# A change to a kernel

A Trainium2 kernel in raw Bass. Each change is traced through the code before it is run; then its result is given, and at the end why.

## The kernel

This version passes the check below. Parts that the changes do not touch are left out, as marked.

~~~python
from contextlib import ExitStack
import concourse.bass as bass
from concourse import mybir
P = 128
F32 = mybir.dt.float32
BF16 = mybir.dt.bfloat16
I32 = mybir.dt.int32
ALU = mybir.AluOpType
ACT = mybir.ActivationFunctionType
AX = mybir.AxisListType
LN_EPS = 1e-5
GT = 4
CREDIT = 2
LEAD = 4
RING = 6
MEAN, RSTD, SCALE, TOKEN, ROW = 128, 129, 130, 131, 132
def nth(g, last=None):
    if isinstance(g, int):
        g = max(g if last is None else min(g, last), -CREDIT)
    return g + 1 + CREDIT
def attention_moe(nc, x, ctx_in, g_xattn, g_ffn, Wq, bq, Wk, bk, Wv, bv, Wr, br, W1, W2, out):
    B, S, D = x.shape
    KD = ctx_in.shape[2]
    KA = KD + 1
    E, _, F = W1.shape
    N = B * S
    TILES = N // P
    NG = TILES // GT
    FC = F // P
    FFN_TILES = (N + E * (P - 1)) // P
    REGION = N + P
    SPARE = FFN_TILES - TILES
    STATS1 = [(0, 1), (1, 2)] + [(g, g + 2) for g in range(2, NG, 2)]
    LOOPS = FFN_TILES // RING
    TW = RING + 2
    TABLE = LOOPS * RING + TW
    FIRST_GROUPS, FIRST_LOOPS = NG - 3, 2
    FIRST_TILES = FIRST_LOOPS * RING
    LATER = TABLE - FIRST_TILES
    assert FIRST_GROUPS * GT * P - E * (P - 1) > (FIRST_TILES - 1) * P
    assert D == P and S == 64 and KD == 64 and GT * P == 512 and NG % 2 == 0 and NG > LEAD and F == 512
    assert (E - 1) * REGION // P < 256
    assert ROW == D + 4 and SPARE < E
    scratch = nc.dram_tensor("scratch", (E * REGION + SPARE * P, ROW), F32, kind="Internal").ap()
    x_tok = x.rearrange("b s d -> (b s) d").rearrange("(t p) d -> p t d", p=P)
    ctx_tok = ctx_in.rearrange("b s d -> (b s) d").rearrange("(t p) d -> p t d", p=P)
    out_tok = out.rearrange("b s d -> (b s) d")
    with ExitStack() as stack:
        def sb(name, shape, dt=F32):
            return stack.enter_context(nc.sbuf_tensor(name, shape, dt))
        def sem(name):
            return stack.enter_context(nc.semaphore(name))
# ... lines 53 to 66 left out
        before = sb("before", [P, P], BF16)
# ... lines 68 to 70 left out
        region_part = sb("region_part", [P, GT, E], BF16)
        region_of = sb("region_of", [1, E])
# ... lines 73 to 111 left out
        pad_rows = sb("pad_rows", [P, ROW])
        multiples = sb("multiples", [1, E, TILES + 1])
        tile_no = sb("tile_no", [1, LATER, E])
        tile_row = sb("tile_row", [1, LATER])
        ones_e = sb("ones_e", [1, E])
        expert = sb("expert", [1, LATER])
        weights_at = sb("weights_at", [1, TABLE], I32)
        tile_at = sb("tile_at", [1, TABLE], I32)
# ... lines 120 to 127 left out
        end_capped = sb("end_capped", [1, E + 1])
        taken = sb("taken", [1, E + 1])
        taken_step = sb("taken_step", [1, E])
        region_step = sb("region_step", [1, E])
        later_row = sb("later_row", [1, LATER])
        counts = sb("counts", [1, E])
        pad_at = sb("pad_at", [1, E], I32)
        full = sb("full", [1, E, TILES])
        n_tiles = sb("n_tiles", [1, E])
        left = sb("left", [1, E])
        end_tile = sb("end_tile", [1, E])
        passed = sb("passed", [1, LATER, E])
        row_step = sb("row_step", [1, E])
        moved = sb("moved", [1, LATER, E])
        moved_rows = sb("moved_rows", [1, LATER])
        tok = [sb(f"tok_{i}", [P, ROW]) for i in range(RING + FIRST_TILES)]
# ... lines 144 to 147 left out
        bank_xT = stack.enter_context(nc.psum_tensor("bank_xT", [P, 512], F32))
        bank_r = stack.enter_context(nc.psum_tensor("bank_r", [P, 512], F32))
        bank_q = stack.enter_context(nc.psum_tensor("bank_q", [P, 512], F32))
        bank_s = stack.enter_context(nc.psum_tensor("bank_s", [P, 512], F32))
        bank_p = stack.enter_context(nc.psum_tensor("bank_p", [P, 512], F32))
        bank_m = stack.enter_context(nc.psum_tensor("bank_m", [P, 512], F32))
        banks_o = stack.enter_context(nc.psum_tensor("banks_o", [P, 2, 512], F32))
        s_ps = bank_s[:, 0:GT * S].rearrange("p (t k) -> p t k", t=GT)
        lg_ps = bank_r[:, 0:GT * E].rearrange("p (t e) -> p t e", t=GT)
        pf_ps = bank_r[:, GT * E:2 * GT * E].rearrange("p (t e) -> p t e", t=GT)
        last_lg_ps = bank_s[:, 0:GT * E].rearrange("p (t e) -> p t e", t=GT)
        first_cnt_ps, cnt_ps = bank_q[:, 0:E], bank_s[:, 0:E]
        o_ps = banks_o[:, :, 0:2 * (D + 1)].rearrange("p b (t c) -> p b t c", c=D + 1)
        wT_ps, wkT_ps = bank_p[:, 0:D], bank_p[:, D:D + KA]
        wqk_ps, bqk_ps, wr_mean_ps = bank_m[:, 0:KA], bank_m[0:KA, KA:KA + 1], bank_r[:, 0:E]
        tT_ps = [bank_xT[:, 0:P], bank_m[:, 0:P]]
        h_ps = [bank_q, bank_p]
        y_ps = [banks_o[:, 0, 0:D], banks_o[:, 1, 0:D]]
# ... lines 166 to 175 left out
        def stages(*names):
            return [sem(n) for n in names]
# ... lines 178 to 187 left out
        first_scattered, scattered = sem("first_scattered"), sem("scattered")
        bn1, bn2, aggregated, max_done, sums_done, scaled_done, routing, recip_done, place_done = (
            sem("bn1"), sem("bn2"), sem("aggregated"), sem("max_done"), sem("sums_done"), sem("scaled_done"),
            sem("routing"), sem("recip_done"), sem("place_done"))
        ROUTING = 7
        eps1, pow1 = sem("eps1"), sem("pow1")
        wait_over, spare_written = sem("wait_over"), sem("spare_written")
        first_counts_done, first_table_ready = sem("first_counts_done"), sem("first_table_ready")
        counts_done, counts_copied, pad_at_ready, table_step, table_ready, pads_written = (
            sem("counts_done"), sem("counts_copied"), sem("pad_at_ready"), sem("table_step"),
            sem("table_ready"), sem("pads_written"))
        pads_ready = sem("pads_ready")
        tok_in = [sem(f"tok_in{i}") for i in range(RING + FIRST_TILES)]
        tok_out = [sem(f"tok_out{i}") for i in range(RING + FIRST_TILES)]
        ffn_dve = tokn_ready, toknT_copied, y_added = stages("tokn_ready", "toknT_copied", "y_added")
        ffn_pe = toknT_done, h_done, y_done = stages("toknT_done", "h_done", "y_done")
        gelu_done, w1_copied = sem("gelu_done"), sem("w1_copied")
        def steps(eng, body, tail):
            for k in range(LEAD):
                body(k, k // 2, k % 2)
            with eng.Fori(LEAD // 2, NG // 2) as i:
                for u in (0, 1):
                    body(i * 2 + u, i, u)
            body(NG, NG // 2, 0)
            tail()
        def x_of(g, t):
            return x_all[:, bass.ds(g * (GT * D) + t * D, D)]
        def live(k, lag):
            return not isinstance(k, int) or 0 <= k - lag < NG
        def tiles(eng, body, iteration=None):
            for j in range(FIRST_TILES):
                if iteration and j % RING == 0:
                    iteration(j // RING)
                body(j, j // RING, j % RING)
            with eng.Fori(FIRST_LOOPS, LOOPS) as i:
                if iteration:
                    iteration(i)
                for u in range(RING):
                    body(i * RING + u, i, u)
            if iteration:
                iteration(LOOPS)
            for j in range(LOOPS * RING, FFN_TILES):
                body(j, LOOPS, j % RING)
        def is_first(i):
            return isinstance(i, int) and i < FIRST_LOOPS
        def slot(i, u):
            return RING + i * RING + u if is_first(i) else u
        def uses(i):
            return 1 if is_first(i) else i - (FIRST_LOOPS - 1)
        def give_credit(eng, sems):
            for s in sems:
                eng.sem_inc(s, CREDIT)
        def wait_apart(eng, s, count):
            eng.wait_ge(s, count)
            eng.sem_inc(wait_over, 1)
        block = stack.enter_context(nc.Block())
        @block.sync
        def _(sp):
            def load_x(i):
                g0, g1 = STATS1[i]
                sp.dma_start(x_all[:, g0 * GT * D:g1 * GT * D].rearrange("p (t d) -> p t d", d=D),
                             x_tok[:, g0 * GT:g1 * GT, :]).then_inc(x_in[i], 16)
            def load_ctx(g, p):
                sp.dma_start(ctx_sb[p][:, :, 0:KD], ctx_tok[:, bass.ds(g * GT, GT), :]).then_inc(ctx_in_sem[p], 16)
            def load_expert(e):
                sp.dma_start(w1_sb[:, bass.ds(e * F, F)], W1.rearrange("e p f -> p e f")[:, bass.ds(e, 1), :]
                             .rearrange("p a f -> p (a f)")).then_inc(expert_w_in, 16)
                sp.dma_start(w2_sb[:, bass.ds(e * F, F)].rearrange("p (c d) -> p c d", d=D),
                             W2.rearrange("e (c p) d -> p (e c) d", p=P)[:, bass.ds(e * FC, FC), :]
                             ).then_inc(expert_w_in, 16)
# ... lines 258 to 278 left out
                for u in (0, 1):
                    g = i * 2 + u
                    sp.wait_ge(mix_done, nth(g - 2))
                    load_ctx(g, u)
                    load_expert(g + (E - NG))
            sp.wait_ge(pads_ready, 1)
            sp.dma_start(scratch[E * REGION:E * REGION + SPARE * P, :].rearrange("(t p) c -> p t c", p=P),
                         pad_rows[:].unsqueeze(1).broadcast_to([P, SPARE, ROW])).then_inc(spare_written, 16)
            at_regs = [sp.alloc_register(f"tile{m}") for m in range(RING)]
            def load_tiles(i, n, again):
                sp.reg_load(at_regs[0:n], tile_at[0:1, bass.ds(i * RING, n)])
                for u, r in enumerate(at_regs[0:n]):
                    at = sp.snap(r, min_val=0, max_val=E * REGION + (SPARE - 1) * P)
                    if again:
                        sp.wait_ge(tok_out[u], uses(i) * 16 - 16)
                    sp.dma_start(tok[slot(i, u)][:], scratch[bass.ds(at, P), :]).then_inc(tok_in[slot(i, u)], 16)
            sp.wait_ge(first_table_ready, 1)
            sp.wait_ge(first_scattered, 16 * GT * FIRST_GROUPS)
            for i in range(FIRST_LOOPS):
                load_tiles(i, RING, False)
            sp.wait_ge(pad_at_ready, 1)
            pad_regs = [sp.alloc_register(f"pad{e}") for e in range(E)]
            sp.reg_load(pad_regs, pad_at[0:1, :])
            for e, reg in enumerate(pad_regs):
                at = sp.snap(reg, min_val=e * REGION, max_val=e * REGION + N)
                sp.dma_start(scratch[bass.ds(at, P), :], pad_rows[:]).then_inc(pads_written, 16)
            sp.wait_ge(table_ready, 1)
            sp.wait_ge(scattered, 16 * GT * (NG - FIRST_GROUPS))
            sp.wait_ge(spare_written, 16)
            sp.wait_ge(pads_written, 16 * E)
            load_tiles(FIRST_LOOPS, RING, False)
            with sp.Fori(FIRST_LOOPS + 1, LOOPS) as i:
                load_tiles(i, RING, True)
            load_tiles(LOOPS, FFN_TILES - LOOPS * RING, True)
            for u in range(RING):
                sp.wait_ge(tok_out[u], 16 * (LOOPS - FIRST_LOOPS + (u < FFN_TILES - LOOPS * RING)))
            for j in range(FIRST_TILES):
                sp.wait_ge(tok_out[RING + j], 16)
        @block.gpsimd
        def _(pool):
# ... lines 319 to 328 left out
            def norm1(i):
                g0, g1 = STATS1[i]
                mean, var = (mv1[:, g0 * GT:g1 * GT, c:c + 1] for c in (0, 1))
                pool.wait_ge(ln1_stats, i + 1)
                nc.gpsimd.tensor_scalar(var, var, LN_EPS, None, ALU.add).then_inc(eps1, 1)
                nc.gpsimd.tensor_scalar(mean, mean, -1.0, None, ALU.mult)
                pool.wait_ge(eps1, i + 1)
                nc.gpsimd.tensor_tensor(var, var, minus_half[:, 0:(g1 - g0) * GT].unsqueeze(2), ALU.pow
                                        ).then_inc(pow1, 1)
                pool.wait_ge(pow1, i + 1)
                nc.gpsimd.tensor_tensor(mean, mean, var, ALU.mult).then_inc(norm1_ready, 1)
            nc.gpsimd.memset(probs[0][:], 0.0)
            nc.gpsimd.memset(probs[1][:], 0.0).then_inc(consts_ready, 1)
            pool.wait_ge(zeroed, 2)
            nc.gpsimd.affine_select(out=before[:], in_=before[:], compare_op=ALU.is_ge, fill=1.0, base=0,
                                    pattern=[[-1, P]], channel_multiplier=1)
            nc.gpsimd.memset(ones_b[:], 1.0)
            nc.gpsimd.memset(so_far[0][:], 0.0)
            nc.gpsimd.iota(region_part[:], [[0, GT], [REGION // P, E]], base=0, channel_multiplier=0,
                           allow_small_or_imprecise_dtypes=True)
            nc.gpsimd.iota(first_wins[:], [[0, GT], [-1, E]], base=E, channel_multiplier=0,
                           allow_small_or_imprecise_dtypes=True).then_inc(consts_ready, 1)
            norm1(0)
            norm1(1)
            nc.gpsimd.iota(rows[:, :, TOKEN:ROW].bitcast(I32), [[P, TILES]], base=0, channel_multiplier=1
                           ).then_inc(ids_ready, 1)
            nc.gpsimd.memset(pad_rows[:, 0:TOKEN], 0.0)
            nc.gpsimd.iota(pad_rows[:, TOKEN:ROW].bitcast(I32), [[0, 1]], base=N,
                           channel_multiplier=0).then_inc(pads_ready, 1)
            norm1(2)
            nc.gpsimd.iota(multiples[:], [[0, E], [P, TILES + 1]], base=0, channel_multiplier=0,
                           allow_small_or_imprecise_dtypes=True)
            norm1(3)
            nc.gpsimd.iota(tile_no[:], [[1, LATER], [0, E]], base=0, channel_multiplier=0,
                           allow_small_or_imprecise_dtypes=True)
            norm1(4)
            nc.gpsimd.iota(tile_row[:], [[P, LATER]], base=0, channel_multiplier=0,
                           allow_small_or_imprecise_dtypes=True)
            nc.gpsimd.iota(region_of[:], [[REGION, E]], base=0, channel_multiplier=0,
                           allow_small_or_imprecise_dtypes=True)
            nc.gpsimd.memset(first_end[:, 0:1], 0.0)
            nc.gpsimd.memset(taken[:, E:E + 1], 0.0)
            nc.gpsimd.memset(ones_e[:], 1.0).then_inc(table_consts, 1)
            def norm2(g):
                mean, var = mv2[g % 2][:, :, 0:1], mv2[g % 2][:, :, 1:2]
                rstd = rows[:, g * GT:(g + 1) * GT, RSTD:SCALE]
                pool.wait_ge(aggregated, g + 1)
                nc.gpsimd.tensor_copy(rows[:, g * GT:(g + 1) * GT, MEAN:RSTD], mean)
                pool.wait_ge(ln2_stats, nth(g))
                nc.gpsimd.tensor_tensor(rstd, var, minus_half[:, 0:GT].unsqueeze(2), ALU.pow).then_inc(rstd2_ready, 1)
            def scatter_rows(g, tiles):
                pool.wait_ge(placed, nth(g))
                for t in tiles:
                    nc.gpsimd.indirect_dma_start(
                        out=scratch, out_offset=bass.IndirectOffsetOnAxis(ap=row_at[:, g * GT + t:g * GT + t + 1], axis=0),
                        in_=rows[:, g * GT + t, :], in_offset=None
                        ).then_inc(first_scattered if g < FIRST_GROUPS else scattered, 16)
            pool.wait_ge(ids_ready, 1)
            norm2(0)
# ... lines 388 to 393 left out
            pool.wait_ge(rstd2_ready, nth(NG - 1))
            scatter_rows(NG - 2, range(GT))
            scatter_rows(NG - 1, range(GT))
            def scatter_tile(j, i, u):
                wait_apart(pool, y_added, nth(j))
                v = slot(i, u)
                nc.gpsimd.indirect_dma_start(
                    out=out_tok, out_offset=bass.IndirectOffsetOnAxis(ap=tok[v][:, TOKEN:ROW].bitcast(I32), axis=0),
                    in_=tok[v][:, 0:D], in_offset=None, bounds_check=N - 1, oob_is_err=False).then_inc(tok_out[v], 16)
            tiles(pool, scatter_tile)
        @block.scalar
        def _(act):
            give_credit(act, by_act)
            act.sem_inc(gelu_done, CREDIT)
# ... lines 408 to 411 left out
            def experts_of(i, n=TW):
                act.reg_load(w_regs[0:n], weights_at[0:1, bass.ds(i * RING, n)])
                w_at[:] = [act.snap(r, min_val=0, max_val=(E - 1) * F) for r in w_regs[0:n]]
            def copy_w1(u):
                nc.scalar.copy(w1_now[u % 2][:], w1_sb[:, bass.ds(w_at[u], F)]).then_inc(w1_copied, 1)
            def evacuate(dst, src, filled, freed, copied, g):
                act.wait_ge(filled, nth(g))
                act.wait_ge(freed, nth(g - 2))
                nc.scalar.copy(dst, src).then_inc(copied, 1)
            def normalise1(g, p):
                last_range = max(i for i, (g0, g1) in enumerate(STATS1) if not isinstance(g, int) or g0 <= g)
                act.wait_ge(norm1_ready, last_range + 1)
                act.wait_ge(xnT_done, nth(g - 2))
                mv_flat = mv1[:].rearrange("p t c -> p (t c)")
                for t in range(GT):
                    def stat(c):
                        return mv_flat[:, bass.ds(g * (GT * 2) + (t * 2 + c), 1)]
                    last = nc.scalar.activation(xn[p][:, t, :], x_of(g, t), ACT.Identity, bias=stat(0), scale=stat(1))
                last.then_inc(xn_ready, 1)
            def copy_qT(g, p):
                act.wait_ge(qT_done, nth(g))
                act.wait_ge(scores_done, nth(g - 2))
                nc.scalar.activation(qT[p][:], bank_q[0:KA, :], ACT.Identity, bias=bqk_sb[:, 0:1]
                                     ).then_inc(qT_copied, 1)
            def copy_probsT(g, p):
                evacuate(probsT[p][:], bank_p[:], probsT_done, mix_done, probsT_copied, g)
            def copy_mixT(g, p):
                evacuate(mixT[p][:], bank_m[0:KA, :], mix_done, attn_done, mixT_copied, g)
            def copy_x2T(g, p):
                evacuate(x2T[p][:], bank_p[:], x2T_done, logits_done, x2T_copied, g)
            def exp_scores(g, p):
                act.wait_ge(shifted_ready, nth(g))
                act.wait_ge(probsT_done, nth(g - 2))
                nc.scalar.activation(probs[p][0:S, :, 0:S], shifted[p][0:S], ACT.Exp)
                nc.scalar.activation(probs[p][S:P, :, S:P], shifted[p][S:P], ACT.Exp).then_inc(probs_ready, 1)
            def exp_logits(g, exp_neg):
                act.wait_ge(logits_ready, nth(g))
                nc.scalar.activation(exp_neg[:], logits[:], ACT.Exp, scale=-1.0).then_inc(exp_ready, 1)
# ... lines 450 to 486 left out
            def gelu(j, i, u):
                act.wait_ge(h_done, nth(j))
                act.wait_ge(y_done, nth(j - 2))
                nc.scalar.activation(hT[u % 2][:], h_ps[u % 2][:], ACT.Gelu).then_inc(gelu_done, 1)
                if isinstance(j, int) and j == FIRST_TILES - 3:
                    act.wait_ge(table_ready, 1)
                    experts_of(FIRST_LOOPS - 1)
                if not isinstance(j, int) or j + 2 < FFN_TILES:
                    copy_w1(u + 2)
            def look_up_experts(i):
                if not isinstance(i, int) or i > 0:
                    experts_of(i, RING if isinstance(i, int) and i == FIRST_LOOPS - 1 else TW)
            tiles(act, gelu, iteration=look_up_experts)
        @block.vector
        def _(dve):
            give_credit(dve, by_dve)
            give_credit(dve, ffn_dve)
            def fold_weights():
                dve.wait_ge(wT_ready, 1)
                nc.vector.tensor_copy(wqT_sb[:], wT_ps)
                nc.vector.tensor_copy(wkT_sb[:], wkT_ps).then_inc(wT_copied, 1)
                dve.wait_ge(folded, 1)
                nc.vector.tensor_copy(wqk_sb[:], wqk_ps).then_inc(folded_copied, 1)
                nc.vector.tensor_copy(bqk_sb[:], bqk_ps).then_inc(folded_copied, 1)
            def scale_weights():
                dve.wait_ge(value_w_in, 32)
                dve.wait_ge(gates_ready, 1)
                nc.vector.tensor_scalar(wvg_sb[:, 0:D], wv_sb[:], tanh_gates[0:KA, 0:1], None, ALU.mult)
                nc.vector.memset(wvg_sb[0:KD, D:D + 1], 0.0)
                nc.vector.memset(wvg_sb[KD:KA, D:D + 1], 1.0).then_inc(wv_ready, 1)
                dve.wait_ge(route_w_in, 32)
                dve.wait_ge(wr_mean_done, 1)
                nc.vector.tensor_tensor(wr_centred[:], wr_sb[:], wr_mean_ps, ALU.subtract).then_inc(wr_ready, 1)
            def layer_stats1(i):
                g0, g1 = STATS1[i]
                dve.wait_ge(x_in[i], 16)
                for t in range(g0 * GT, g1 * GT):
                    last = nc.vector.bn_stats(stats1[:, t, :], x_of(0, t))
                last.then_inc(bn1, 1)
                dve.wait_ge(bn1, i + 1)
                for t in range(g0 * GT, g1 * GT):
                    last = nc.vector.bn_aggr(mv1[:, t, :], stats1[:, t, :])
                last.then_inc(ln1_stats, 1)
            def softmax_shift(g, p):
                dve.wait_ge(scores_done, nth(g))
                nc.vector.tensor_reduce(rowmax[:], s_ps, AX.X, ALU.max).then_inc(max_done, 1)
                dve.wait_ge(max_done, g + 1)
                dve.wait_ge(probs_ready, nth(g - 2))
                nc.vector.tensor_tensor(shifted[p][:], s_ps, rowmax[:].unsqueeze(2).broadcast_to([P, GT, S]),
                                        ALU.subtract).then_inc(shifted_ready, 1)
            def layer_stats2(g, p):
                dve.wait_ge(x2_ready, nth(g))
                for t in range(GT):
                    last = nc.vector.bn_stats(stats2[:, t, :], x2[p][:, t, :])
                last.then_inc(bn2, 1)
            def aggregate_stats2(g, p):
                wait_apart(dve, bn2, g + 1)
                wait_apart(dve, rstd2_ready, nth(g - 2))
                for t in range(GT):
                    last = nc.vector.bn_aggr(mv2[p][:, t, :], stats2[:, t, :])
                last.then_inc(aggregated, 1)
                dve.wait_ge(aggregated, g + 1)
                nc.vector.tensor_scalar(mv2[p][:, :, 1:2], mv2[p][:, :, 1:2], LN_EPS, None, ALU.add
                                        ).then_inc(ln2_stats, 1)
                nc.vector.tensor_copy(rows[:, bass.ds(g * GT, GT), 0:D], x2[p][:])
            def column(g, c):
                return rows[:, bass.ds(g * GT, GT), c:c + 1]
            def route_logits(g, lg_ps=lg_ps):
                wide = [P, GT, E]
                dve.wait_ge(logits_done, nth(g))
                dve.wait_ge(rstd2_ready, nth(g))
                nc.vector.tensor_tensor(scaled[:], lg_ps, column(g, RSTD).broadcast_to(wide), ALU.mult
                                        ).then_inc(scaled_done, 1)
                dve.wait_ge(scaled_done, g + 1)
                dve.wait_ge(exp_ready, nth(g - 1))
                nc.vector.tensor_tensor(logits[:], scaled[:], br_sb[:].unsqueeze(1).broadcast_to(wide), ALU.add
                                        ).then_inc(logits_ready, 1)
            def residual_and_choose(k, u, adds, chooses, copies=(), exp_neg=exp_neg):
                r, g, p = k - 2, k - 3, 1 - u
                wide = [P, GT, E]
                def residual(t):
                    if adds:
                        last = nc.vector.scalar_tensor_tensor(
                            out=x2[u][:, t, :], in0=o_ps[:, t // 2, t % 2, 0:D],
                            scalar=inv_sum[:, t // 2, t % 2, :], in1=x_of(r, t), op0=ALU.mult, op1=ALU.add)
                        if t == GT - 1:
                            last.then_inc(x2_ready, 1)
                    elif t >= GT - len(copies):
                        j = copies[t - GT]
                        copy_transposed(j, j % 2)
                if chooses:
                    dve.wait_ge(exp_ready, nth(g))
                    nc.vector.tensor_scalar(one_plus[:], exp_neg[:], 1.0, None, ALU.add).then_inc(routing, 1)
                    dve.wait_ge(routing, g * ROUTING + 1)
                    nc.vector.tensor_reduce(least[:], one_plus[:], AX.X, ALU.min).then_inc(routing, 1)
                if adds:
                    dve.wait_ge(attn_done, nth(r))
# ... lines 584 to 592 left out
                if chooses:
                    dve.wait_ge(routing, g * ROUTING + 3)
                    nc.vector.tensor_tensor(rank_max[:], is_max[:], first_wins[:], ALU.mult).then_inc(routing, 1)
                residual(1)
                if chooses:
                    dve.wait_ge(routing, g * ROUTING + 4)
                    nc.vector.tensor_reduce(best[:], rank_max[:], AX.X, ALU.max).then_inc(routing, 1)
                residual(2)
                if chooses:
# ... lines 602 to 616 left out
            def place_rows(g, p):
                dve.wait_ge(prefix_done, nth(g))
                nc.vector.tensor_tensor(place_of[:], pf_ps, onehot[p][:], ALU.mult).then_inc(place_done, 1)
                dve.wait_ge(place_done, g + 1)
                with nc.allow_low_precision(reason="whole numbers below 2**24 are exact"):
                    nc.vector.tensor_reduce(row_at[:, bass.ds(g * GT, GT)], place_of[:], AX.X, ALU.add
                                            ).then_inc(placed, 1)
            def body(k, i, u):
                v = 1 - u
# ... lines 626 to 638 left out
            def tail():
# ... lines 640 to 656 left out
                place_rows(NG - 2, 0)
                residual_and_choose(NG + 2, 0, False, True, exp_neg=exp_neg_last)
                copy_transposed(3, 1)
                normalise_tile(4, 0, 4)
                count_taken_tiles()
                dve.wait_ge(counts_done, 1)
                nc.vector.tensor_copy(counts[:], cnt_ps[0:1, :]).then_inc(counts_copied, 1)
                dve.wait_ge(counts_copied, 1)
                nc.vector.tensor_tensor(pad_at[:], counts[:], region_of[:], ALU.add).then_inc(pad_at_ready, 1)
                place_rows(NG - 1, 1)
            table = [0]
            def link(ins):
                table[0] += 1
                ins.then_inc(table_step, 1)
                dve.wait_ge(table_step, table[0])
            def find_first_tiles():
                deep = [1, FIRST_TILES, E]
                dve.wait_ge(table_consts, 1)
                dve.wait_ge(first_counts_done, 1)
                link(nc.vector.tensor_copy(first_counts[:], first_cnt_ps[0:1, :]))
                link(nc.vector.tensor_tensor(first_full[:], first_counts[:].unsqueeze(2).broadcast_to([1, E, FIRST_TILES]),
                                             multiples[:, :, 1:FIRST_TILES + 1], ALU.is_ge))
                link(nc.vector.tensor_reduce(first_n[:], first_full[:], AX.X, ALU.add))
                link(nc.vector.tensor_tensor_scan(first_end[:, 1:E + 1], ones_e[:], first_n[:], 0.0,
                                                  ALU.mult, ALU.add))
                link(nc.vector.tensor_tensor(first_passed[:], first_end[:, 1:E + 1].unsqueeze(1).broadcast_to(deep),
                                             tile_no[:, 0:FIRST_TILES, :], ALU.is_le))
# ... lines 684 to 695 left out
            def count_taken_tiles():
                link(nc.vector.tensor_scalar(end_capped[:], first_end[:], float(FIRST_TILES), None, ALU.min))
                link(nc.vector.tensor_tensor(taken[:, 0:E], end_capped[:, 1:E + 1], end_capped[:, 0:E],
                                             ALU.subtract))
                nc.vector.scalar_tensor_tensor(out=later_row[:], in0=taken[:, 0:1].broadcast_to([1, LATER]),
                                               scalar=float(P), in1=tile_row[:], op0=ALU.mult, op1=ALU.add)
                link(nc.vector.tensor_tensor(taken_step[:], taken[:, 1:E + 1], taken[:, 0:E], ALU.subtract))
                link(nc.vector.tensor_scalar(region_step[:], taken_step[:], float(P), float(REGION),
                                             ALU.mult, ALU.add))
            def find_later_tiles():
                link(nc.vector.tensor_tensor(full[:], counts[:].unsqueeze(2).broadcast_to([1, E, TILES]),
                                             multiples[:, :, 0:TILES], ALU.is_gt))
                link(nc.vector.tensor_reduce(n_tiles[:], full[:], AX.X, ALU.add))
            def sum_tiles():
                link(nc.vector.tensor_tensor(left[:], n_tiles[:], taken[:, 0:E], ALU.subtract))
                nc.vector.scalar_tensor_tensor(out=row_step[:], in0=left[:], scalar=float(-P), in1=region_step[:],
                                               op0=ALU.mult, op1=ALU.add)
                link(nc.vector.tensor_tensor_scan(end_tile[:], ones_e[:], left[:], 0.0, ALU.mult, ALU.add))
            def pass_experts():
                deep = [1, LATER, E]
                link(nc.vector.tensor_tensor(passed[:], end_tile[:].unsqueeze(1).broadcast_to(deep), tile_no[:],
                                             ALU.is_le))
                link(nc.vector.tensor_tensor(moved[:], passed[:], row_step[:].unsqueeze(1).broadcast_to(deep),
                                             ALU.mult))
            def place_later_tiles():
                nc.vector.tensor_reduce(moved_rows[:], moved[:], AX.X, ALU.add)
                link(nc.vector.tensor_reduce(expert[:], passed[:], AX.X, ALU.add))
                nc.vector.tensor_tensor(tile_at[:, FIRST_TILES:TABLE], moved_rows[:], later_row[:], ALU.add)
                nc.vector.tensor_scalar(weights_at[:, FIRST_TILES:TABLE], expert[:], float(E - 1), float(F), ALU.min,
                                        ALU.mult).then_inc(table_ready, 1)
            LATER_TABLE = (find_later_tiles, sum_tiles, pass_experts, place_later_tiles)
            def normalise_tile(j, i, u):
                v = slot(i, u)
                dve.wait_ge(tok_in[v], uses(i) * 16)
                dve.wait_ge(toknT_done, nth(j - 2))
                nc.vector.tensor_scalar(tokn[u % 2][:], tok[v][:, 0:D], tok[v][:, MEAN:RSTD], tok[v][:, RSTD:SCALE],
                                        ALU.subtract, ALU.mult).then_inc(tokn_ready, 1)
            def copy_transposed(j, u):
                dve.wait_ge(toknT_done, nth(j))
                dve.wait_ge(h_done, nth(j - 2))
                nc.vector.tensor_copy(toknT[u % 2][:], tT_ps[u % 2]).then_inc(toknT_copied, 1)
            def residual2(j, i, u):
                tile = tok[slot(i, u)]
                dve.wait_ge(y_done, nth(j))
                nc.vector.scalar_tensor_tensor(out=tile[:, 0:D], in0=y_ps[u % 2], scalar=tile[:, SCALE:TOKEN],
                                               in1=tile[:, 0:D], op0=ALU.mult, op1=ALU.add).then_inc(y_added, 1)
            def tile(j, i, u):
                if not isinstance(j, int) or 2 <= j and j + 2 < FFN_TILES:
                    copy_transposed(j + 2, u + 2)
                    if not isinstance(j, int) or j + 3 < FFN_TILES:
                        normalise_tile(j + 3, i + (u + 3) // RING, (u + 3) % RING)
                if isinstance(j, int) and 2 <= j < 2 + len(LATER_TABLE):
                    LATER_TABLE[j - 2]()
                residual2(j, i, u)
            layer_stats1(0)
            fold_weights()
            layer_stats1(1)
            scale_weights()
            layer_stats1(2)
            dve.wait_ge(consts_ready, 3)
            steps(dve, body, tail)
            tiles(dve, tile)
        @block.tensor
        def _(pe):
            give_credit(pe, by_pe)
            give_credit(pe, ffn_pe)
            def keep_busy(n):
                for _ in range(n):
                    nc.tensor.matmul(bank_s[:], ident[:], probs[0][:], start=True, stop=True)
# ... lines 765 to 768 left out
            nc.tensor.transpose(wT_ps, wq_sb[:], ident[:])
            nc.tensor.transpose(wkT_ps, wk_sb[:], ident[0:KA, 0:KA]).then_inc(wT_ready, 1)
            pe.wait_ge(wT_copied, 1)
            nc.tensor.matmul(wqk_ps, wqT_sb[:], wkT_sb[:], start=True, stop=True)
            nc.tensor.matmul(bqk_ps, wkT_sb[:], bq_col[:], start=True, stop=True).then_inc(folded, 1)
            keep_busy(1)
            pe.wait_ge(route_w_in, 32)
            pe.wait_ge(zeroed, 2)
            nc.tensor.matmul(wr_mean_ps, averaging[:], wr_sb[:], start=True, stop=True).then_inc(wr_mean_done, 1)
            def transposes(dst, src, done):
                for t in range(GT):
                    last = nc.tensor.transpose(dst[:, t * P:(t + 1) * P], src[t], ident[:])
                last.then_inc(done, 1)
            def scores(g, p):
                pe.wait_ge(qT_copied, nth(g))
                pe.wait_ge(ctxT_copied, nth(g))
                pe.wait_ge(shifted_ready, nth(g - 1))
                for t in range(GT):
                    for b in range(2):
                        cols = slice(t * P + b * S, t * P + b * S + S)
                        last = nc.tensor.matmul(s_ps[b * S:b * S + S, t, :], qT[p][:, cols], ctxT[p][:, cols],
                                                start=True, stop=True)
                last.then_inc(scores_done, 1)
            def prefix(g, p):
                pe.wait_ge(onehot_ready, nth(g))
                pe.wait_ge(placed, nth(g - 1))
                pe.wait_ge(consts_ready, 3)
                nc.tensor.matmul(pf_ps, before[:], onehot[p][:], start=True, stop=False)
                for t in range(GT - 1):
                    nc.tensor.matmul(pf_ps[:, t + 1:GT, :], ones_b[:],
                                     onehot[p][:, t:t + 1, :].broadcast_to([P, GT - 1 - t, E]),
                                     start=False, stop=False)
                nc.tensor.matmul(pf_ps, ones_b[:], region_part[:], start=False, stop=False)
                nc.tensor.matmul(pf_ps, ones_b[:], so_far[p][:].unsqueeze(1).broadcast_to([P, GT, E]),
                                 start=False, stop=True).then_inc(prefix_done, 1)
            def transpose_probs(g, p):
                pe.wait_ge(probs_ready, nth(g))
                pe.wait_ge(x2T_copied, nth(g - 2))
                transposes(bank_p, [probs[p][:, t, :] for t in range(GT)], probsT_done)
            def transpose_x2(g, p):
                pe.wait_ge(x2_ready, nth(g))
                pe.wait_ge(probsT_copied, nth(g + 1, NG - 1))
                pe.wait_ge(x2T_copied, nth(g - 1))
                transposes(bank_p, [x2[p][:, t, :] for t in range(GT)], x2T_done)
            def mix(g, p):
                pe.wait_ge(probsT_copied, nth(g))
                pe.wait_ge(mixT_copied, nth(g - 1))
                for t in range(GT):
                    last = nc.tensor.matmul(bank_m[0:KA, t * P:(t + 1) * P], ctx_sb[p][:, t, :],
                                            probsT[p][:, t * P:(t + 1) * P], start=True, stop=True)
                last.then_inc(mix_done, 1)
            def attend(g, p):
                pe.wait_ge(mixT_copied, nth(g))
                pe.wait_ge(x2_ready, nth(g - 1))
                for t in range(GT):
                    last = nc.tensor.matmul(o_ps[:, t // 2, t % 2, :], mixT[p][:, t * P:(t + 1) * P], wvg_sb[:],
                                            start=True, stop=True)
                last.then_inc(attn_done, 1)
            def route(g, p, lg_ps):
                pe.wait_ge(x2T_copied, nth(g))
                for t in range(GT):
                    last = nc.tensor.matmul(lg_ps[:, t, :], x2T[p][:, t * P:(t + 1) * P], wr_centred[:],
                                            start=(t == 0), stop=(t == GT - 1))
                last.then_inc(logits_done, 1)
            def body(k, i, u):
# ... lines 834 to 840 left out
                if live(k, 1):
                    pe.wait_ge(xnT_copied, nth(k - 1))
                    pe.wait_ge(qT_copied, nth(k - 2))
                    nc.tensor.matmul(bank_q[0:KA, :], wqk_sb[:], xnT[v][:], start=True, stop=True).then_inc(qT_done, 1)
                    pe.wait_ge(ctx_in_sem[v], (i + u) * 16)
                    transposes(bank_xT[0:KA, :], [ctx_sb[v][:, t, :] for t in range(GT)], ctxT_done)
# ... lines 847 to 856 left out
                if live(k, 3):
                    pe.wait_ge(placed, nth(k - 4))
                    route(k - 3, v, lg_ps)
                if isinstance(k, int) and k == 2:
# ... lines 861 to 863 left out
            def transpose_tile(j, u):
                pe.wait_ge(tokn_ready, nth(j))
                pe.wait_ge(toknT_copied, nth(j - 2))
                nc.tensor.transpose(tT_ps[u % 2], tokn[u % 2][:], ident[:]).then_inc(toknT_done, 1)
            def up(j, u):
                pe.wait_ge(toknT_copied, nth(j))
                pe.wait_ge(w1_copied, j + 1)
                pe.wait_ge(gelu_done, nth(j - 2))
                for c in range(FC):
                    last = nc.tensor.matmul(h_ps[u % 2][:, c * P:(c + 1) * P], w1_now[u % 2][:, c * P:(c + 1) * P],
                                            toknT[u % 2][:], start=True, stop=True)
                last.then_inc(h_done, 1)
            def tail():
# ... lines 877 to 884 left out
                attend(NG - 1, 1)
                pe.wait_ge(placed, nth(NG - 3))
                route(NG - 2, 0, lg_ps)
                transpose_x2(NG - 1, 1)
# ... lines 889 to 896 left out
            def end_routing():
                pe.wait_ge(onehot_ready, nth(NG - 1))
                pe.wait_ge(logits_ready, nth(NG - 1))
                nc.tensor.matmul(cnt_ps, ones_b[:], so_far[NG % 2][:], start=True, stop=True).then_inc(counts_done, 1)
                prefix(NG - 1, 1)
            steps(pe, body, tail)
            w_regs = [pe.alloc_register(f"w{m}") for m in range(RING)]
            w_at = []
            def experts_of(i):
                pe.reg_load(w_regs, weights_at[0:1, bass.ds(i * RING, RING)])
                w_at[:] = [pe.snap(r, min_val=0, max_val=(E - 1) * F) for r in w_regs]
            def down(j, u, at):
                pe.wait_ge(gelu_done, nth(j))
                pe.wait_ge(y_added, nth(j - 2))
                for c in range(FC):
                    last = nc.tensor.matmul(y_ps[u % 2], hT[u % 2][:, c * P:(c + 1) * P],
                                            w2_sb[:, bass.ds(at + c * D, D)], start=(c == 0), stop=(c == FC - 1))
                last.then_inc(y_done, 1)
            pe.wait_ge(expert_w_in, 16 * 2 * E)
            pe.wait_ge(first_table_ready, 1)
            def tile(j, i, u):
                if not isinstance(j, int) or 1 <= j and j + 2 < FFN_TILES:
                    transpose_tile(j + 2, u)
                if not isinstance(j, int) or 1 <= j and j + 1 < FFN_TILES:
                    up(j + 1, u + 1)
                if isinstance(j, int) and j == 1:
                    end_routing()
                down(j, u, w_at[u])
                if isinstance(j, int) and j == FIRST_TILES - 1:
                    pe.wait_ge(table_ready, 1)
            tiles(pe, tile, iteration=experts_of)
_INS = ["x", "ctx_512", "g_xattn", "g_ffn", "L0_xattn_Wq", "L0_xattn_bq", "L0_xattn_Wk", "L0_xattn_bk",
        "L0_xattn_Wv", "L0_xattn_bv", "L0_ffn_Wr", "L0_ffn_br", "L0_ffn_W1", "L0_ffn_W2"]
def kernel(**inputs):
    import numpy as _np
    import concourse.bacc as _bacc
    from concourse import mybir as _mybir
# ... lines 934 to 936 left out
    for name in _INS:
        a = _np.ascontiguousarray(inputs[name])
        arrays[f"in_{name}_dram"] = a
        args.append(nc.dram_tensor(f"in_{name}_dram", a.shape, _mybir.dt.from_np(a.dtype), kind="ExternalInput").ap())
    shape = _np.shape(inputs["x"])
    args.append(nc.dram_tensor("out_0_dram", shape, _mybir.dt.float32, kind="ExternalOutput").ap())
# ... lines 943 to 946 left out
~~~

## The check

Each version is built for the chip and then run in the instruction-level simulator with its race detector on. The run must end, and the outputs must be finite and agree with the reference within bounds. A version can fail by a data race, a semaphore race, a deadlock, NaN or inf, wrong values, a read of memory that it has not written, or a refusal by the build. The simulator fills memory that was never written with NaN and refuses most reads of bytes that still belong to an earlier tile.

## Change 1, to the kernel above

~~~diff
--- before.py
+++ after.py
@@ -29,7 +29,6 @@
     FC = F // P
     FFN_TILES = (N + E * (P - 1)) // P
     REGION = N + P
-    SPARE = FFN_TILES - TILES
     STATS1 = [(0, 1), (1, 2)] + [(g, g + 2) for g in range(2, NG, 2)]
     LOOPS = FFN_TILES // RING
     TW = RING + 2
@@ -39,9 +38,9 @@
     LATER = TABLE - FIRST_TILES
     assert FIRST_GROUPS * GT * P - E * (P - 1) > (FIRST_TILES - 1) * P
     assert D == P and S == 64 and KD == 64 and GT * P == 512 and NG % 2 == 0 and NG > LEAD and F == 512
-    assert (E - 1) * REGION // P < 256
-    assert ROW == D + 4 and SPARE < E
-    scratch = nc.dram_tensor("scratch", (E * REGION + SPARE * P, ROW), F32, kind="Internal").ap()
+    assert (E - 1) * REGION // P + 1 < 256
+    assert ROW == D + 4
+    scratch = nc.dram_tensor("scratch", (E * REGION, ROW), F32, kind="Internal").ap()
     x_tok = x.rearrange("b s d -> (b s) d").rearrange("(t p) d -> p t d", p=P)
     ctx_tok = ctx_in.rearrange("b s d -> (b s) d").rearrange("(t p) d -> p t d", p=P)
     out_tok = out.rearrange("b s d -> (b s) d")
@@ -131,7 +130,17 @@
         region_step = sb("region_step", [1, E])
         later_row = sb("later_row", [1, LATER])
         counts = sb("counts", [1, E])
-        pad_at = sb("pad_at", [1, E], I32)
+        last_at = sb("last_at", [1, E + 1])
+        last_step = sb("last_step", [1, E])
+        last_moved = sb("last_moved", [1, LATER, E])
+        last_row = sb("last_row", [1, LATER])
+        unshifted = sb("unshifted", [1, LATER])
+        starts = sb("starts", [1, LATER])
+        repeats = sb("repeats", [1, LATER])
+        ones_row = sb("ones_row", [1, P])
+        row_no = sb("row_no", [P, 1])
+        skip = sb("skip", [P, LATER])
+        token_at = sb("token_at", [P, LATER], I32)
         full = sb("full", [1, E, TILES])
         n_tiles = sb("n_tiles", [1, E])
         left = sb("left", [1, E])
@@ -156,7 +165,7 @@
         lg_ps = bank_r[:, 0:GT * E].rearrange("p (t e) -> p t e", t=GT)
         pf_ps = bank_r[:, GT * E:2 * GT * E].rearrange("p (t e) -> p t e", t=GT)
         last_lg_ps = bank_s[:, 0:GT * E].rearrange("p (t e) -> p t e", t=GT)
-        first_cnt_ps, cnt_ps = bank_q[:, 0:E], bank_s[:, 0:E]
+        first_cnt_ps, cnt_ps, repeats_ps = bank_q[:, 0:E], bank_s[:, 0:E], bank_r[:, 0:LATER]
         o_ps = banks_o[:, :, 0:2 * (D + 1)].rearrange("p b (t c) -> p b t c", c=D + 1)
         wT_ps, wkT_ps = bank_p[:, 0:D], bank_p[:, D:D + KA]
         wqk_ps, bqk_ps, wr_mean_ps = bank_m[:, 0:KA], bank_m[0:KA, KA:KA + 1], bank_r[:, 0:E]
@@ -191,11 +200,10 @@
             sem("routing"), sem("recip_done"), sem("place_done"))
         ROUTING = 7
         eps1, pow1 = sem("eps1"), sem("pow1")
-        wait_over, spare_written = sem("wait_over"), sem("spare_written")
+        wait_over, guards_written = sem("wait_over"), sem("guards_written")
         first_counts_done, first_table_ready = sem("first_counts_done"), sem("first_table_ready")
-        counts_done, counts_copied, pad_at_ready, table_step, table_ready, pads_written = (
-            sem("counts_done"), sem("counts_copied"), sem("pad_at_ready"), sem("table_step"),
-            sem("table_ready"), sem("pads_written"))
+        counts_done, table_step, table_ready = sem("counts_done"), sem("table_step"), sem("table_ready")
+        repeats_done, skip_ready = sem("repeats_done"), sem("skip_ready")
         pads_ready = sem("pads_ready")
         tok_in = [sem(f"tok_in{i}") for i in range(RING + FIRST_TILES)]
         tok_out = [sem(f"tok_out{i}") for i in range(RING + FIRST_TILES)]
@@ -282,13 +290,13 @@
                     load_ctx(g, u)
                     load_expert(g + (E - NG))
             sp.wait_ge(pads_ready, 1)
-            sp.dma_start(scratch[E * REGION:E * REGION + SPARE * P, :].rearrange("(t p) c -> p t c", p=P),
-                         pad_rows[:].unsqueeze(1).broadcast_to([P, SPARE, ROW])).then_inc(spare_written, 16)
+            sp.dma_start(scratch.rearrange("(e r) c -> r e c", r=REGION)[0:P, :, :],
+                         pad_rows[:].unsqueeze(1).broadcast_to([P, E, ROW])).then_inc(guards_written, 16)
             at_regs = [sp.alloc_register(f"tile{m}") for m in range(RING)]
             def load_tiles(i, n, again):
                 sp.reg_load(at_regs[0:n], tile_at[0:1, bass.ds(i * RING, n)])
                 for u, r in enumerate(at_regs[0:n]):
-                    at = sp.snap(r, min_val=0, max_val=E * REGION + (SPARE - 1) * P)
+                    at = sp.snap(r, min_val=0, max_val=E * REGION - P)
                     if again:
                         sp.wait_ge(tok_out[u], uses(i) * 16 - 16)
                     sp.dma_start(tok[slot(i, u)][:], scratch[bass.ds(at, P), :]).then_inc(tok_in[slot(i, u)], 16)
@@ -296,16 +304,9 @@
             sp.wait_ge(first_scattered, 16 * GT * FIRST_GROUPS)
             for i in range(FIRST_LOOPS):
                 load_tiles(i, RING, False)
-            sp.wait_ge(pad_at_ready, 1)
-            pad_regs = [sp.alloc_register(f"pad{e}") for e in range(E)]
-            sp.reg_load(pad_regs, pad_at[0:1, :])
-            for e, reg in enumerate(pad_regs):
-                at = sp.snap(reg, min_val=e * REGION, max_val=e * REGION + N)
-                sp.dma_start(scratch[bass.ds(at, P), :], pad_rows[:]).then_inc(pads_written, 16)
             sp.wait_ge(table_ready, 1)
             sp.wait_ge(scattered, 16 * GT * (NG - FIRST_GROUPS))
-            sp.wait_ge(spare_written, 16)
-            sp.wait_ge(pads_written, 16 * E)
+            sp.wait_ge(guards_written, 16)
             load_tiles(FIRST_LOOPS, RING, False)
             with sp.Fori(FIRST_LOOPS + 1, LOOPS) as i:
                 load_tiles(i, RING, True)
@@ -344,7 +345,7 @@
                                     pattern=[[-1, P]], channel_multiplier=1)
             nc.gpsimd.memset(ones_b[:], 1.0)
             nc.gpsimd.memset(so_far[0][:], 0.0)
-            nc.gpsimd.iota(region_part[:], [[0, GT], [REGION // P, E]], base=0, channel_multiplier=0,
+            nc.gpsimd.iota(region_part[:], [[0, GT], [REGION // P, E]], base=1, channel_multiplier=0,
                            allow_small_or_imprecise_dtypes=True)
             nc.gpsimd.iota(first_wins[:], [[0, GT], [-1, E]], base=E, channel_multiplier=0,
                            allow_small_or_imprecise_dtypes=True).then_inc(consts_ready, 1)
@@ -362,12 +363,15 @@
             nc.gpsimd.iota(tile_no[:], [[1, LATER], [0, E]], base=0, channel_multiplier=0,
                            allow_small_or_imprecise_dtypes=True)
             norm1(4)
-            nc.gpsimd.iota(tile_row[:], [[P, LATER]], base=0, channel_multiplier=0,
+            nc.gpsimd.iota(tile_row[:], [[P, LATER]], base=P, channel_multiplier=0,
                            allow_small_or_imprecise_dtypes=True)
             nc.gpsimd.iota(region_of[:], [[REGION, E]], base=0, channel_multiplier=0,
                            allow_small_or_imprecise_dtypes=True)
             nc.gpsimd.memset(first_end[:, 0:1], 0.0)
             nc.gpsimd.memset(taken[:, E:E + 1], 0.0)
+            nc.gpsimd.memset(last_at[:, E:E + 1], 0.0)
+            nc.gpsimd.memset(ones_row[:], 1.0)
+            nc.gpsimd.iota(row_no[:], [[0, 1]], base=0, channel_multiplier=1, allow_small_or_imprecise_dtypes=True)
             nc.gpsimd.memset(ones_e[:], 1.0).then_inc(table_consts, 1)
             def norm2(g):
                 mean, var = mv2[g % 2][:, :, 0:1], mv2[g % 2][:, :, 1:2]
@@ -397,8 +401,9 @@
             def scatter_tile(j, i, u):
                 wait_apart(pool, y_added, nth(j))
                 v = slot(i, u)
+                at = tok[v][:, TOKEN:ROW].bitcast(I32) if is_first(i) else token_at[:, u:u + 1]
                 nc.gpsimd.indirect_dma_start(
-                    out=out_tok, out_offset=bass.IndirectOffsetOnAxis(ap=tok[v][:, TOKEN:ROW].bitcast(I32), axis=0),
+                    out=out_tok, out_offset=bass.IndirectOffsetOnAxis(ap=at, axis=0),
                     in_=tok[v][:, 0:D], in_offset=None, bounds_check=N - 1, oob_is_err=False).then_inc(tok_out[v], 16)
             tiles(pool, scatter_tile)
         @block.scalar
@@ -660,9 +665,9 @@
                 normalise_tile(4, 0, 4)
                 count_taken_tiles()
                 dve.wait_ge(counts_done, 1)
-                nc.vector.tensor_copy(counts[:], cnt_ps[0:1, :]).then_inc(counts_copied, 1)
-                dve.wait_ge(counts_copied, 1)
-                nc.vector.tensor_tensor(pad_at[:], counts[:], region_of[:], ALU.add).then_inc(pad_at_ready, 1)
+                link(nc.vector.tensor_copy(counts[:], cnt_ps[0:1, :]))
+                link(nc.vector.tensor_tensor(last_at[:, 0:E], counts[:], region_of[:], ALU.add))
+                nc.vector.tensor_tensor(last_step[:], last_at[:, 1:E + 1], last_at[:, 0:E], ALU.subtract)
                 place_rows(NG - 1, 1)
             table = [0]
             def link(ins):
@@ -715,12 +720,18 @@
                 deep = [1, LATER, E]
                 link(nc.vector.tensor_tensor(passed[:], end_tile[:].unsqueeze(1).broadcast_to(deep), tile_no[:],
                                              ALU.is_le))
+                nc.vector.tensor_tensor(last_moved[:], passed[:], last_step[:].unsqueeze(1).broadcast_to(deep), ALU.mult)
                 link(nc.vector.tensor_tensor(moved[:], passed[:], row_step[:].unsqueeze(1).broadcast_to(deep),
                                              ALU.mult))
             def place_later_tiles():
-                nc.vector.tensor_reduce(moved_rows[:], moved[:], AX.X, ALU.add)
-                link(nc.vector.tensor_reduce(expert[:], passed[:], AX.X, ALU.add))
-                nc.vector.tensor_tensor(tile_at[:, FIRST_TILES:TABLE], moved_rows[:], later_row[:], ALU.add)
+                nc.vector.tensor_reduce(last_row[:], last_moved[:], AX.X, ALU.add)
+                link(nc.vector.tensor_reduce(moved_rows[:], moved[:], AX.X, ALU.add))
+                nc.vector.tensor_reduce(expert[:], passed[:], AX.X, ALU.add)
+                link(nc.vector.tensor_tensor(unshifted[:], moved_rows[:], later_row[:], ALU.add))
+                link(nc.vector.scalar_tensor_tensor(out=starts[:], in0=last_row[:], scalar=last_at[:, 0:1],
+                                                    in1=unshifted[:], op0=ALU.add, op1=ALU.min))
+                nc.vector.tensor_copy(tile_at[:, FIRST_TILES:TABLE], starts[:])
+                nc.vector.tensor_tensor(repeats[:], unshifted[:], starts[:], ALU.subtract)
                 nc.vector.tensor_scalar(weights_at[:, FIRST_TILES:TABLE], expert[:], float(E - 1), float(F), ALU.min,
                                         ALU.mult).then_inc(table_ready, 1)
             LATER_TABLE = (find_later_tiles, sum_tiles, pass_experts, place_later_tiles)
@@ -734,8 +745,18 @@
                 dve.wait_ge(toknT_done, nth(j))
                 dve.wait_ge(h_done, nth(j - 2))
                 nc.vector.tensor_copy(toknT[u % 2][:], tT_ps[u % 2]).then_inc(toknT_copied, 1)
+            def find_repeats():
+                dve.wait_ge(repeats_done, 1)
+                nc.vector.tensor_scalar(skip[:], repeats_ps, row_no[:], float(N), ALU.is_gt, ALU.mult
+                                        ).then_inc(skip_ready, 1)
+                dve.wait_ge(skip_ready, 1)
             def residual2(j, i, u):
                 tile = tok[slot(i, u)]
+                if not is_first(i):
+                    v = slot(i, u)
+                    dve.wait_ge(tok_in[v], uses(i) * 16)
+                    nc.vector.tensor_tensor(token_at[:, u:u + 1], tile[:, TOKEN:ROW].bitcast(I32),
+                                            skip[:, bass.ds(j - FIRST_TILES, 1)], ALU.max)
                 dve.wait_ge(y_done, nth(j))
                 nc.vector.scalar_tensor_tensor(out=tile[:, 0:D], in0=y_ps[u % 2], scalar=tile[:, SCALE:TOKEN],
                                                in1=tile[:, 0:D], op0=ALU.mult, op1=ALU.add).then_inc(y_added, 1)
@@ -747,6 +768,8 @@
                 if isinstance(j, int) and 2 <= j < 2 + len(LATER_TABLE):
                     LATER_TABLE[j - 2]()
                 residual2(j, i, u)
+                if isinstance(j, int) and j == FIRST_TILES - 1:
+                    find_repeats()
             layer_stats1(0)
             fold_weights()
             layer_stats1(1)
@@ -924,6 +947,9 @@
                 down(j, u, w_at[u])
                 if isinstance(j, int) and j == FIRST_TILES - 1:
                     pe.wait_ge(table_ready, 1)
+                    pe.wait_ge(placed, nth(NG - 1))
+                    nc.tensor.matmul(repeats_ps, ones_row[:], repeats[:], start=True, stop=True
+                                     ).then_inc(repeats_done, 1)
             tiles(pe, tile, iteration=experts_of)
 _INS = ["x", "ctx_512", "g_xattn", "g_ffn", "L0_xattn_Wq", "L0_xattn_bq", "L0_xattn_Wk", "L0_xattn_bk",
         "L0_xattn_Wv", "L0_xattn_bv", "L0_ffn_Wr", "L0_ffn_br", "L0_ffn_W1", "L0_ffn_W2"]
~~~

### Trace

1. Hunks in order.
   - Constants: `SPARE` goes, the bf16 assert gains `+ 1`, and `scratch` shrinks to `E * REGION` rows.
   - SBUF: `pad_at` goes. In come `last_at`, `last_step`, `last_moved`, `last_row`, `unshifted`, `starts`, `repeats`, `ones_row`, `row_no`, `skip`, `token_at`.
   - PSUM: `repeats_ps = bank_r[:, 0:LATER]`.
   - Semaphores: `spare_written`, `counts_copied`, `pad_at_ready`, `pads_written` go. `guards_written`, `repeats_done`, `skip_ready` come.
   - SP: one guard DMA over the first P rows of each region; the dynamic pad writes go.
   - Pool: `region_part` gets base 1 and `tile_row` base P; three more constants; offsets come from `token_at` for later tiles.
   - DVE: `last_at` and `last_step` in the tail, start and repeat tables, `find_repeats`, a `token_at` write in `residual2`.
   - PE: a `placed` wait and a K=1 matmul after j = FIRST_TILES - 1.

2. Sizes. `norm1(0)` to `norm1(4)` match five ranges (0,1),(1,2),(2,4),(4,6),(6,8), so NG=8, TILES=32, N=4096, REGION=4224. With E=8: FFN_TILES = 5112//128 = 39, LOOPS=6, TABLE=44, FIRST_TILES=12, LATER=32. The assert gives 7*33+1 = 232 < 256, so `region_part` is exact in bf16. New SBUF is about 2.4 KiB per partition (`last_moved` 1024 B, `ones_row` 512 B, four rows of 128 B, `skip` and `token_at` 128 B each). The large buffers (`rows` about 17 KB, `tok` 18*528 B, `x_all` and the weights 16 KB each) leave ample room.

3. Layout. The ones matmul over `region_part` adds 128*(33e+1) = e*4224+128, so rows of expert e start after 128 guard rows. With all 4096 tokens on one expert the last row is e*4224+4223, inside the region. The guard DMA covers e*4224 to e*4224+127, with shapes [128, 8, 132] on both sides. No scatter address meets a guard row, so the two need no order.

4. Can a later tile read an unwritten row? For tile k of an expert with count c, `unshifted` is e*4224+128+128k and the other `min` operand is `last_at[e]` = e*4224+c. A full tile keeps its start. A last tile starts at e*4224+c and ends exactly after the last token. With c=50, k=0 it reads 78 guard rows and 50 tokens. SP waits `scattered`, the earlier `first_scattered`, and `guards_written` before `load_tiles(FIRST_LOOPS, ...)`. Every row is written.

5. Are repeated rows stored twice? `repeats` = 128(k+1)-c, between 0 and 127 for a last tile, and 0 for a full one. Rows with `repeats > row_no` get N through `is_gt, mult`. `ALU.max` with the token makes the offset N, dropped by `bounds_check=N - 1`. For c=50 rows 0 to 77 are dropped. Exactly the guard rows and the already handled rows go.

6. Spare tiles past all experts: all `passed` are 1, and `last_at[0]` plus the steps sums to `last_at[E]`, memset to 0. `unshifted` = 128+128m+8*4224-128*sum(left) is positive because m >= sum(left). So `starts` is 0 (finite guards), `repeats` is huge, and every row is skipped. The largest start is 7*4224+4096 = 33664 = E*REGION-P, the snap bound.

7. First tiles: the lines that build their `tile_at` are left out. They must carry the P shift, which they do if they use `tile_row`, as `later_row` does. The printed part does not show it. This stays open.

8. DVE read-after-write in the tables. `last_at` is linked before `last_step`. `last_step` is followed by linked operations before `pass_experts`. `last_moved` precedes the linked `moved`; `last_row` precedes the linked `moved_rows`; `expert` precedes the linked `unshifted`; `starts` is linked before its two readers. ScalarE and VectorE queues are strict FIFO by the Trainium skill's PSUM page, and each dependent read has a completed semaphore behind it. `last_at[:, E]` comes from Pool before `table_consts`, awaited in `find_first_tiles`. The linked counter stays sequential, and `tail` runs after `link` is defined.

9. Constants on other engines. `ones_row` and `row_no` are written before the `ones_e` memset that increments `table_consts`. Could Q7 cores 1 to 7 still be writing `row_no` when that fires? The Trainium skill's GPSIMD reference says an instruction completes only when all eight cores are done, and each core takes them in turn, so its increment covers the iota. PE gets `ones_row` through `table_ready`, which DVE raises after `table_consts`.

10. Bank r. The new matmul writes columns 0:32, shared with `lg_ps`; `pf_ps` is 32:64 in the same bank. A DVE read of either would be a collision. PE waits `placed` to nth(7)=10, raised by the reduce that follows `place_of` with its own wait. `place_rows(NG - 1, 1)` is DVE's last printed use of the bank. `prefix(NG - 1, 1)` is earlier on PE. DVE reads `repeats_ps` only after `repeats_done`. The K=1 operands start at partition 0, output is 128 partitions by 32 fp32. Legal. `repeats` is written before the instruction raising `table_ready`.

11. Does `find_repeats` close a cycle? DVE raises `table_ready` in tile(5). DVE tile(10) does `copy_transposed(12)` and `normalise_tile(13)`. PE tile(11) needs `tokn_ready` for 13, `toknT_copied` for 12, `w1_copied` 13, and `y_added` for 9, all given by then; ACT's wait on `table_ready` at j=9 also clears. PE then runs `down(11)` and the repeats matmul. DVE in tile(11) needs `toknT_done` 13 and `y_done` 11, both before that matmul, then `repeats_done`. The `normalise_tile(14)` load needs only SP's first later loop. PE never waits on DVE past that point before the matmul. No cycle.

12. Is `token_at[:, u]` overwritten while a scatter still reads it? At j=18, u=0, i=3: DVE waits `tok_in[0]` >= 32. SP issued that load after `tok_out[0]` >= uses(3)*16-16 = 16, the completion of scatter 12, which used column 0. At j=12 it is first use. The last trip, j=38, i=6, u=2, waits 80 after `tok_out` 64. Ordered each time.

13. Does Pool see `token_at`? It waits `y_added`, carried by the next DVE instruction in FIFO order after the `token_at` write. `skip` is read at column j-12: 0 to 23 in the loop, 24 to 26 after, inside 32. It was awaited through `skip_ready`. First tiles keep their own TOKEN column.

14. Operand kinds. `tensor_tensor` max takes int32 and fp32, both SBUF starting at partition 0, into int32. VectorE converts and computes in fp32, exact below 2^24, and values reach 4096. `tensor_scalar` from PSUM with an fp32 [P,1] scalar plus an immediate is one PSUM tensor input. Both stand.

15. Removed waits: `pad_at_ready` and `pads_written` protected only the removed DMAs; `counts_copied` is replaced by a link. No printed line uses a removed name. `tok_in` is waited on again with the same value, and no further increment can come before that tile's scatter.

16. Weighing. No printed fault was found. The riskiest new access is the reused `token_at` column, closed by `sp.wait_ge(tok_out[u], uses(i) * 16 - 16)` ahead of the load that DVE awaits. The residual risk is the unseen first-tile formula and the mixed-dtype max. The forecast is a pass.

Verdict before the run: it passes the check (chance of passing: 85 in 100).

### Result

The version passed the check. It also gave the right result on a Trainium2 chip.

## Why change 1 passed

A near version read memory that it had not written, or went out of bounds:

~~~text
RuntimeError: Attempt to read data for sbuf tensor skip (id: 110) accessed memory that's uninitialized
~~~

From that version to this one:

~~~diff
--- before.py
+++ after.py
@@ -754,6 +754,4 @@
                 tile = tok[slot(i, u)]
                 if not is_first(i):
-                    if isinstance(j, int) and j == FIRST_TILES:
-                        find_repeats()
                     v = slot(i, u)
                     dve.wait_ge(tok_in[v], uses(i) * 16)
@@ -771,4 +769,6 @@
                     LATER_TABLE[j - 2]()
                 residual2(j, i, u)
+                if isinstance(j, int) and j == FIRST_TILES - 1:
+                    find_repeats()
             layer_stats1(0)
             fold_weights()
~~~

The easiest thing to break was the single write of `skip`. `residual2` reads `skip[:, bass.ds(j - FIRST_TILES, 1)]` for every later tile, and only `find_repeats` writes it. In `tiles`, `j` is a Python integer for 0 to 11; after that comes `with eng.Fori(FIRST_LOOPS, LOOPS) as i`, where `j` is the loop expression `i * RING + u`. The integers resume at `LOOPS * RING`.

The near version called `find_repeats` inside `if not is_first(i)` under `isinstance(j, int) and j == FIRST_TILES`. Tile 12 is reached only inside the `Fori`, so that test is false on every trace of the body. The call is never emitted, and the first later tile reads an unwritten `skip`, which is the buffer the message names.

The passing line tests `j == FIRST_TILES - 1` after `residual2(j, i, u)`. That is the last unrolled tile before the loop, so the write is emitted once, ahead of the loop. PE sends its matmul under the same test, and `dve.wait_ge(repeats_done, 1)` and `dve.wait_ge(skip_ready, 1)` order PSUM read and later `skip` reads. The rule comes from the code: a Python test for an integer `j` cannot select a trip of a `Fori` in which `j` is a loop expression.

The trace in hindsight. Steps 11 and 13 decided it: `find_repeats` runs in tile(11), before columns 0 to 23 are read in the loop. Neither says that tile 12 is no Python integer, the near version's fault.

Step 11 is false in "PE never waits on DVE past that point before the matmul": after `down(11)` PE waits on `table_ready` and `placed`, both raised by DVE. They are given in DVE's tile(5) and in its tail, so there is still no cycle.

Step 2 takes E=8, which is not printed, and weight sizes from left-out lines. Step 7 left the first-tile rows open; the correct outputs settle that, as they do the mixed-dtype max of step 14.

To carry over. When one-time setup moves into a helper shared by unrolled tiles and a `Fori` body, check that the Python condition guarding it is true on some unrolled tile before the first looped read of the buffer.
